# Layer norm, ReLU, adjacency-masked graph attention, residual add on eight batches

A Trainium2 kernel in raw Bass, and a series of changes to it. Each change is traced through the code, then its result is given.

The kernel handles 8 batches of 1024 rows as 8 tiles of 128 rows each, two batches (16 tiles) per trip, four trips in all: three in a `Fori` and a last one written after it. The sync engine loads `x` and `adj` and stores `o_sb`; gpsimd turns `adj` into an additive mask and normalises `x`; the tensor engine makes scores, transposes and aggregates in PSUM; the scalar engine runs the exponential and PSUM copies; the vector engine masks, applies the leaky slope and finishes each tile. Every engine runs its own stream, and counting semaphores order all shared buffers, several of them with a starting increment of one. The vector engine keeps the smallest masked score in `least`; a value below `FLAG_BELOW` means that `adj` held something other than 0 or 1, and every engine then repeats all batches in a flagged pass with four edge types.

## The reference

~~~python
import numpy as np
import jax
import jax.numpy as jnp
def _softmax(x, axis=-1):
    return jax.nn.softmax(x, axis=axis)
def _gelu(x):
    return jax.nn.gelu(x, approximate=True)
def _silu(x):
    return jax.nn.silu(x)
def _sigmoid(x):
    return jax.nn.sigmoid(x)
def _layernorm(x, axis=-1, eps=1e-05):
    m = jnp.mean(x, axis=axis, keepdims=True)
    v = jnp.var(x, axis=axis, keepdims=True)
    return (x - m) / jnp.sqrt(v + eps)
def _scatter_add(tgt, idx, src, axis=0):
    return tgt.at[idx].add(src)
def _segment_sum(src, seg, n):
    return jax.ops.segment_sum(src, seg, n)
kernel_name = 'mk_adj_preln_d1_adj_r2_30c0c3'
def setup_inputs(seed: int=0):
    np.random.seed(seed)
    _w = jnp.asarray
    def _rec_inputs():
        import jax
        import jax.numpy as jnp
        _gk = jax.random.key(seed)
        x = -0.0002422 + 1 * jax.random.normal(jax.random.fold_in(_gk, 1), (8, 1024, 128), jnp.float32)
        _a = jax.random.bernoulli(jax.random.fold_in(_gk, 2), 0.00195312, (8, 1024, 1024))
        adj = _a.astype(jnp.int32)
        return (x, adj)
    x, adj = _rec_inputs()
    def _L0_gnn_setup():
        import jax, jax.numpy as jnp
        import numpy as np
        NEG_INF = -9000000000000000.0
        LEAKY_SLOPE = 0.2
        key = jax.random.key(seed)
        k1, k2, k3, k4, k5, k6 = jax.random.split(key, 6)
        B, N, D = (256, 200, 128)
        hidden = jax.random.normal(k1, (B, N, D), dtype=jnp.float32)
        adj = jax.random.randint(k2, (B, N, N), 0, 5, dtype=jnp.int32)
        a0 = jax.random.normal(k3, (D,), dtype=jnp.float32)
        a1 = jax.random.normal(k4, (D,), dtype=jnp.float32)
        a2 = jax.random.normal(k5, (D,), dtype=jnp.float32)
        a3 = jax.random.normal(k6, (D,), dtype=jnp.float32)
        return {'hidden': hidden, 'adj': adj, 'a0': a0, 'a1': a1, 'a2': a2, 'a3': a3}
    _L0_gnn_all = _L0_gnn_setup()
    _L0_gnn_in = {k: v for k, v in _L0_gnn_all.items() if k in ('a0', 'a1', 'a2', 'a3')}
    del _L0_gnn_all
    return {'x': x, 'adj': adj, 'L0_gnn_a0': _L0_gnn_in['a0'], 'L0_gnn_a1': _L0_gnn_in['a1'], 'L0_gnn_a2': _L0_gnn_in['a2'], 'L0_gnn_a3': _L0_gnn_in['a3']}
def reference(x, adj, L0_gnn_a0, L0_gnn_a1, L0_gnn_a2, L0_gnn_a3):
    import jax
    import jax.numpy as jnp
    def _L0_gnn_ref(hidden, adj, a0, a1, a2, a3):
        import jax, jax.numpy as jnp
        import numpy as np
        NEG_INF = -9000000000000000.0
        LEAKY_SLOPE = 0.2
        def edge_score(a):
            s = jnp.einsum('bid,bjd->bij', hidden * a, hidden)
            return jax.nn.leaky_relu(s, LEAKY_SLOPE)
        e0, e1, e2, e3 = (edge_score(a0), edge_score(a1), edge_score(a2), edge_score(a3))
        alpha = jnp.where(adj == 1, e0, NEG_INF)
        alpha = jnp.where(adj == 2, e1, alpha)
        alpha = jnp.where(adj == 3, e2, alpha)
        alpha = jnp.where(adj == 4, e3, alpha)
        alpha = jax.nn.softmax(alpha, axis=-1)
        return jnp.matmul(alpha, hidden)
    h = jnp.maximum(_layernorm(x, axis=-1), 0.0)
    x = x + _L0_gnn_ref(h, adj, L0_gnn_a0, L0_gnn_a1, L0_gnn_a2, L0_gnn_a3)
    return x
_drawn_inputs = setup_inputs
def setup_inputs(seed=0):
    import zlib
    import numpy as np
    out = dict(_drawn_inputs(seed))
    spreads = {}
    factors = {}
    for name, (base, spread) in spreads.items():
        noise = np.random.default_rng([zlib.crc32(name.encode()), seed]).standard_normal(out[name].shape)
        drawn = base * np.exp(spread * noise) if base else spread * noise
        out[name] = jnp.asarray(drawn.astype(out[name].dtype))
    for name, factor in factors.items():
        out[name] = (out[name] * factor).astype(out[name].dtype)
    return out
~~~

## The kernel

This version passes the check below.

~~~python
from contextlib import ExitStack
import concourse.bass as bass
from concourse import mybir
F32 = mybir.dt.float32
BF16 = mybir.dt.bfloat16
I32 = mybir.dt.int32
U32 = mybir.dt.uint32
ALU = mybir.AluOpType
ACT = mybir.ActivationFunctionType
AX_X = mybir.AxisListType.X
P = 128
SLOPE = 0.2
EPS = 1e-5
BIG = 2.0 ** 90
FLAG_BELOW = -(2.0 ** 80)
def build(nc, x, adj, a0, a1, a2, a3, out):
    B, N, D = x.shape
    T = N // P
    BPI = 2
    K = BPI * T
    ITERS = B // BPI
    assert D == P and N == 1024 and B % BPI == 0
    HALF = N // 2
    ADJ_SLOTS = 4
    MASK_SLOTS = 4
    STORE = 4
    OUT_SLOTS = K // STORE
    STATS_STEPS, NORM_STEP, TURN_STEPS = (1, 2), 3, (4, 5)
    ctx = ExitStack()
    with ctx:
        def sb(name, shape, dt=F32):
            return ctx.enter_context(nc.sbuf_tensor(name, shape, dt))
        def ps(name, shape, dt=F32):
            return ctx.enter_context(nc.psum_tensor(name, shape, dt))
        def sem(name):
            return ctx.enter_context(nc.semaphore(name))
        ident = sb("ident", [P, P])
        neg_half = sb("neg_half", [P, T])
        a_col = sb("a_col", [P, 4])
        neg_a = sb("neg_a", [P, 4])
        x_sb = sb("x_sb", [P, 2, T, D])
        h_sb = sb("h_sb", [P, 2, T, D])
        hT = sb("hT", [P, 2, N])
        haT = sb("haT", [P, 4, N])
        stats = sb("stats", [P, T, 6])
        mv = sb("mv", [P, T, 2])
        neg_mean = sb("neg_mean", [P, T])
        var_eps = sb("var_eps", [P, T])
        rstd = sb("rstd", [P, T])
        adj_sb = sb("adj_sb", [P, ADJ_SLOTS, 2, N], I32)
        mask = sb("mask", [P, MASK_SLOTS, N], BF16)
        masked = sb("masked", [P, N])
        leaky = sb("leaky", [P, 2, N])
        prob = sb("prob", [P, 2, N])
        probT = sb("probT", [P, N])
        neg_max = sb("neg_max", [P, K])
        bias = sb("bias", [P, K])
        row_sum = sb("row_sum", [P, K])
        inv_sum = sb("inv_sum", [P, K])
        least = sb("least", [P, K])
        lane_least = sb("lane_least", [P, 1])
        all_least = sb("all_least", [1, 1])
        hit = sb("hit", [P, N], I32)
        flag = sb("flag", [1, 1], I32)
        o_sb = sb("o_sb", [P, OUT_SLOTS, STORE, D])
        scores = ps("scores", [P, 2, N])
        pT = ps("pT", [P, 2, HALF])
        agg = ps("agg", [P, D])
        turn = ps("turn", [P, HALF])
        a_loaded = sem("a_loaded")
        waits_taken = sem("waits_taken")
        x_loaded = [sem(f"x_loaded{i}") for i in range(2)]
        adj_loaded = [sem(f"adj_loaded{i}") for i in range(ADJ_SLOTS)]
        zeroed = sem("zeroed")
        ident_ready = sem("ident_ready")
        neg_a_ready = sem("neg_a_ready")
        stats_ready = sem("stats_ready")
        mv_ready = sem("mv_ready")
        moments_ready = sem("moments_ready")
        rstd_ready = sem("rstd_ready")
        normed = sem("normed")
        h_ready = sem("h_ready")
        turned = sem("turned")
        hT_ready = sem("hT_ready")
        haT_ready = sem("haT_ready")
        mask_ready = sem("mask_ready")
        scores_ready = sem("scores_ready")
        masked_ready = sem("masked_ready")
        bias_ready = sem("bias_ready")
        leaky_ready = sem("leaky_ready")
        prob_ready = sem("prob_ready")
        pT_ready = sem("pT_ready")
        probT_ready = sem("probT_ready")
        agg_ready = sem("agg_ready")
        inv_ready = sem("inv_ready")
        o_ready = sem("o_ready")
        least_ready = sem("least_ready")
        lane_least_ready = sem("lane_least_ready")
        lanes_turned = sem("lanes_turned")
        all_least_ready = sem("all_least_ready")
        hit_ready = sem("hit_ready")
        picked0 = sem("picked0")
        picked = sem("picked")
        compared = sem("compared")
        least_of_row = sem("least_of_row")
        flag_ready = sem("flag_ready")
        stored = [sem(f"stored{i}") for i in range(OUT_SLOTS)]
        x_v = x.rearrange("b (t p) d -> b p t d", p=P)
        out_v = out.rearrange("b (t p) d -> b p t d", p=P)
        adj_v = adj.rearrange("b (t p) n -> b p t n", p=P)
        def stand_alone(eng):
            eng.sem_inc(waits_taken, 1)
        with nc.Block() as block:
            @block.sync
            def _(eng):
                def load_x(b, slot):
                    eng.dma_start(x_sb[:, slot], x_v[b]).then_inc(x_loaded[slot], 16)
                def load_adj(b, t):
                    slot = t // 2 % ADJ_SLOTS
                    eng.dma_start(adj_sb[:, slot], adj_v[b, :, t:t + 2, :]).then_inc(adj_loaded[slot], 16)
                def store(b, q, slot, done):
                    eng.wait_ge(o_ready, done + 1)
                    eng.dma_start(out_v[b, :, STORE * q:STORE * (q + 1), :],
                                  o_sb[:, slot]).then_inc(stored[slot], 16)
                def store_of(it, q):
                    store(it * BPI + q * STORE // T, q % (T // STORE), q, it * K + (q + 1) * STORE)
                def body(it, last):
                    for k in range(0, K, 2):
                        if k % T == 0 and not (last and k):
                            eng.wait_ge(o_ready, it * K + k + 1)
                            load_x(it * BPI + k // T + 1, (k // T + 1) % 2)
                        ahead = k + 2 * ADJ_SLOTS
                        if not (last and ahead >= K):
                            eng.wait_ge(mask_ready, it * K + k + 2)
                            load_adj(it * BPI + ahead // T, ahead % T)
                        if k and k % STORE == 0:
                            store_of(it, k // STORE - 1)
                    store_of(it, OUT_SLOTS - 1)
                for s in stored:
                    eng.sem_inc(s, 1)
                load_x(0, 0)
                for i, a in enumerate((a0, a1, a2, a3)):
                    eng.dma_start(a_col[:, i:i + 1], a.rearrange("(d o) -> d o", o=1)).then_inc(a_loaded, 16)
                for s in range(ADJ_SLOTS):
                    load_adj(0, 2 * s)
                with eng.Fori(0, ITERS - 1) as it:
                    body(it, False)
                body(ITERS - 1, True)
                for s in stored:
                    eng.wait_ge(s, 16 * ITERS + 1)
                eng.wait_ge(flag_ready, 1)
                with eng.If(eng.value_load(flag[0:1, 0:1]) != 0):
                    with eng.Fori(0, B) as b:
                        eng.wait_ge(o_ready, (b + B) * T + 1)
                        load_x(b, 0)
                        eng.wait_ge(compared, b * T + 1)
                        for s in range(ADJ_SLOTS):
                            load_adj(b, 2 * s)
                        for q in range(T // STORE):
                            store(b, q, q, (b + B) * T + (q + 1) * STORE)
                    for q in range(T // STORE):
                        eng.wait_ge(stored[q], 16 * (ITERS + B) + 1)
            @block.gpsimd
            def _(eng):
                def convert(loads, k):
                    eng.wait_ge(adj_loaded[k // 2 % ADJ_SLOTS], 16 * loads)
                    stand_alone(eng)
                    eng.tensor_scalar(mask[:, k % MASK_SLOTS], adj_sb[:, k // 2 % ADJ_SLOTS, k % 2].bitcast(U32),
                                      -BIG, BIG, ALU.mult, ALU.add).then_inc(mask_ready, 1)
                def normalise(c, slot):
                    eng.wait_ge(mv_ready, (c + 1) * T)
                    stand_alone(eng)
                    eng.tensor_scalar(neg_mean[:, :], mv[:, :, 0], -1.0, 0.0, ALU.mult, ALU.add).then_inc(moments_ready, 1)
                    eng.tensor_scalar(var_eps[:, :], mv[:, :, 1], EPS, 1.0, ALU.add, ALU.mult).then_inc(moments_ready, 1)
                    eng.wait_ge(moments_ready, 2 * c + 2)
                    eng.tensor_tensor(rstd[:, :], var_eps[:, :], neg_half[:, :], ALU.pow).then_inc(rstd_ready, 1)
                    eng.wait_ge(rstd_ready, c + 1)
                    stand_alone(eng)
                    for t in range(T):
                        eng.tensor_scalar(h_sb[:, slot, t], x_sb[:, slot, t], neg_mean[:, t:t + 1], rstd[:, t:t + 1],
                                          ALU.add, ALU.mult).then_inc(normed, 1)
                    eng.wait_ge(normed, (c + 1) * T)
                    stand_alone(eng)
                    eng.tensor_scalar(h_sb[:, slot], h_sb[:, slot], 3.0e38, 0.0, ALU.min, ALU.max).then_inc(h_ready, 1)
                def body(it, last):
                    for k in range(K):
                        ahead = k + MASK_SLOTS
                        if not (last and ahead >= K):
                            eng.wait_ge(masked_ready, it * K + k + 1)
                            convert(it * (K // 2 // ADJ_SLOTS) + ahead // 2 // ADJ_SLOTS + 1, ahead)
                        if k % T == NORM_STEP and not (last and k > T):
                            c = it * BPI + k // T + 1
                            eng.wait_ge(agg_ready, (c - 1) * T + 1)
                            normalise(c, (k // T + 1) % 2)
                eng.memset(ident[:, :], 0.0).then_inc(zeroed, 1)
                eng.memset(neg_half[:, :], -0.5).then_inc(zeroed, 1)
                eng.wait_ge(zeroed, 2)
                eng.affine_select(out=ident[:, :], in_=ident[:, :], compare_op=ALU.not_equal, fill=1.0,
                                  base=0, pattern=[[-1, P]], channel_multiplier=1).then_inc(ident_ready, 1)
                normalise(0, 0)
                for k in range(MASK_SLOTS):
                    convert(1, k)
                with eng.Fori(0, ITERS - 1) as it:
                    body(it, False)
                body(ITERS - 1, True)
                eng.wait_ge(flag_ready, 1)
                with eng.If(eng.value_load(flag[0:1, 0:1]) != 0):
                    with eng.Fori(0, B) as b:
                        eng.wait_ge(agg_ready, (b + B) * T + 1)
                        normalise(b + B, 0)
            @block.tensor
            def _(eng):
                def turn_h(c, slot, half):
                    eng.wait_ge(h_ready, c + 1)
                    eng.wait_ge(hT_ready, 2 * c + half)
                    for j in range(T // 2):
                        ins = eng.transpose(turn[:, j * P:(j + 1) * P], h_sb[:, slot, half * T // 2 + j], ident[:, :])
                    ins.then_inc(turned, 1)
                def score(bank, slot, t, which):
                    for j in range(2):
                        ins = eng.matmul(scores[:, bank, j * HALF:(j + 1) * HALF], haT[:, which, t * P:(t + 1) * P],
                                         hT[:, slot, j * HALF:(j + 1) * HALF], start=True, stop=True)
                    ins.then_inc(scores_ready, 1)
                def score_tile(it, k):
                    if k % T == 0:
                        eng.wait_ge(hT_ready, 2 * (it * BPI + k // T) + 2)
                        eng.wait_ge(haT_ready, 2 * (it * BPI + k // T) + 2)
                    if k >= 2:
                        eng.wait_ge(masked_ready, it * K + k - 1)
                    score(k % 2, k // T % 2, k % T, k // T % 2)
                def turn_prob(g, src):
                    eng.wait_ge(prob_ready, g + 1)
                    for j in range(2):
                        for i in range(T // 2):
                            b = j * T // 2 + i
                            ins = eng.transpose(pT[:, j, i * P:(i + 1) * P], prob[:, src, b * P:(b + 1) * P], ident[:, :])
                        ins.then_inc(pT_ready, 1)
                def aggregate(g, slot):
                    eng.wait_ge(o_ready, g + 1)
                    for b in range(T):
                        if b % (T // 2) == 0:
                            eng.wait_ge(probT_ready, g * 2 + 1 + b // (T // 2))
                        ins = eng.matmul(agg[:, :], probT[:, b * P:(b + 1) * P], h_sb[:, slot, b],
                                         start=(b == 0), stop=(b == T - 1))
                    ins.then_inc(agg_ready, 1)
                def body(it, last):
                    for k in range(K):
                        turn_prob(it * K + k, k % 2)
                        if not (last and k + 2 >= K):
                            score_tile(it, k + 2)
                        aggregate(it * K + k, k // T)
                        if k % T in TURN_STEPS and not (last and k > T):
                            turn_h(it * BPI + k // T + 1, (k // T + 1) % 2, TURN_STEPS.index(k % T))
                eng.sem_inc(agg_ready, 1)
                eng.wait_ge(ident_ready, 1)
                for half in range(2):
                    turn_h(0, 0, half)
                score_tile(0, 0)
                score_tile(0, 1)
                with eng.Fori(0, ITERS - 1) as it:
                    body(it, False)
                body(ITERS - 1, True)
                eng.wait_ge(lane_least_ready, 1)
                eng.transpose(turn[0:1, 0:P], lane_least[:, :], ident[:, :]).then_inc(lanes_turned, 1)
                eng.wait_ge(flag_ready, 1)
                with eng.If(eng.value_load(flag[0:1, 0:1]) != 0):
                    with eng.Fori(0, B) as b:
                        for half in range(2):
                            turn_h(b + B, 0, half)
                        eng.wait_ge(hT_ready, 2 * (b + B) + 2)
                        eng.wait_ge(haT_ready, 2 * (b + B) + 2)
                        for t in range(T):
                            for a in range(4):
                                if a >= 2:
                                    eng.wait_ge(picked, 4 * (b * T + t) + a - 1)
                                score(a % 2, 0, t, a)
                            turn_prob((b + B) * T + t, 0)
                            aggregate((b + B) * T + t, 0)
            @block.scalar
            def _(eng):
                def copy_probT(g):
                    for j in range(2):
                        eng.wait_ge(pT_ready, g * 2 + j + 1)
                        nc.scalar.copy(probT[:, j * HALF:(j + 1) * HALF], pT[:, j]).then_inc(probT_ready, 1)
                def exponential(g, slot, col):
                    eng.wait_ge(leaky_ready, g + 1)
                    nc.scalar.activation(prob[:, slot], leaky[:, slot], ACT.Exp, bias=bias[:, col:col + 1], scale=-1.0,
                                         accum_out=row_sum[:, col:col + 1]).then_inc(prob_ready, 1)
                def copy_hT(c, slot, half):
                    eng.wait_ge(turned, c * 2 + half + 1)
                    nc.scalar.copy(hT[:, slot, half * HALF:(half + 1) * HALF], turn[:, :]).then_inc(hT_ready, 1)
                def body(it, last):
                    for k in range(K):
                        copy_probT(it * K + k)
                        if not (last and k + 1 >= K):
                            exponential(it * K + k + 1, (k + 1) % 2, (k + 1) % K)
                        if k % T in TURN_STEPS and not (last and k > T):
                            copy_hT(it * BPI + k // T + 1, (k // T + 1) % 2, TURN_STEPS.index(k % T))
                for half in range(2):
                    copy_hT(0, 0, half)
                exponential(0, 0, 0)
                with eng.Fori(0, ITERS - 1) as it:
                    body(it, False)
                body(ITERS - 1, True)
                eng.wait_ge(flag_ready, 1)
                with eng.If(eng.value_load(flag[0:1, 0:1]) != 0):
                    with eng.Fori(0, B) as b:
                        for half in range(2):
                            copy_hT(b + B, 0, half)
                        for t in range(T):
                            exponential((b + B) * T + t, 0, t)
                            copy_probT((b + B) * T + t)
            @block.vector
            def _(eng):
                def moments(c, slot, tiles):
                    for t in tiles:
                        eng.bn_stats(stats[:, t], x_sb[:, slot, t]).then_inc(stats_ready, 1)
                    eng.wait_ge(stats_ready, c * T + tiles[-1] + 1)
                    stand_alone(eng)
                    for t in tiles:
                        eng.bn_aggr(mv[:, t], stats[:, t]).then_inc(mv_ready, 1)
                def scale_hT(c, src, half, slots):
                    eng.wait_ge(hT_ready, c * 2 + half + 1)
                    for slot, a in slots:
                        ins = eng.tensor_scalar(haT[:, slot, half * HALF:(half + 1) * HALF],
                                                hT[:, src, half * HALF:(half + 1) * HALF],
                                                neg_a[:, a:a + 1], None, ALU.mult)
                    ins.then_inc(haT_ready, 1)
                def leaky_relu(g, slot, col):
                    eng.scalar_tensor_tensor(bias[:, col:col + 1], neg_max[:, col:col + 1], SLOPE, neg_max[:, col:col + 1],
                                             op0=ALU.mult, op1=ALU.min).then_inc(bias_ready, 1)
                    eng.scalar_tensor_tensor(leaky[:, slot], masked[:, :], SLOPE, masked[:, :],
                                             op0=ALU.mult, op1=ALU.min).then_inc(leaky_ready, 1)
                def mask_scores(it, k):
                    col = k % K
                    if k == K:
                        eng.wait_ge(least_ready, it + 2)
                    eng.wait_ge(leaky_ready, it * K + k)
                    eng.wait_ge(mask_ready, it * K + k + 1)
                    eng.wait_ge(scores_ready, it * K + k + 1)
                    stand_alone(eng)
                    eng.tensor_tensor_reduce(masked[:, :], mask[:, k % MASK_SLOTS], scores[:, k % 2], 1.0, 3.0e38, ALU.add,
                                             ALU.min, neg_max[:, col:col + 1]).then_inc(masked_ready, 1)
                    eng.wait_ge(masked_ready, it * K + k + 1)
                    if k >= 2:
                        eng.wait_ge(prob_ready, it * K + k - 1)
                    leaky_relu(it * K + k, k % 2, col)
                def finish(g, k, slot, x_slot, t, stores):
                    eng.wait_ge(prob_ready, g + 1)
                    eng.reciprocal(inv_sum[:, k:k + 1], row_sum[:, k:k + 1]).then_inc(inv_ready, 1)
                    eng.wait_ge(inv_ready, g + 1)
                    eng.wait_ge(agg_ready, g + 2)
                    if k % STORE == 0:
                        eng.wait_ge(stored[slot], stores * 16 + 1)
                    eng.scalar_tensor_tensor(o_sb[:, slot, k % STORE], agg[:, :], inv_sum[:, k:k + 1],
                                             x_sb[:, x_slot, t], op0=ALU.mult, op1=ALU.add).then_inc(o_ready, 1)
                def body(it, last):
                    for k in range(K):
                        if not (last and k + 2 >= K):
                            mask_scores(it, k + 2)
                        if k % T in STATS_STEPS and not (last and k > T):
                            slot = (k // T + 1) % 2
                            eng.wait_ge(x_loaded[slot], (it + k // T + 1) * 16)
                            n = T // len(STATS_STEPS)
                            i = STATS_STEPS.index(k % T)
                            moments(it * BPI + k // T + 1, slot, range(i * n, (i + 1) * n))
                        finish(it * K + k, k, k // STORE, k // T, k % T, it)
                        if k % T in TURN_STEPS and not (last and k > T):
                            scale_hT(it * BPI + k // T + 1, (k // T + 1) % 2, TURN_STEPS.index(k % T), [((k // T + 1) % 2, 0)])
                        if k == K - 3:
                            eng.wait_ge(least_ready, it + 1)
                            eng.tensor_tensor(least[:, :], least[:, :], neg_max[:, :], ALU.min).then_inc(least_ready, 1)
                eng.sem_inc(o_ready, 1)
                eng.sem_inc(compared, 1)
                eng.memset(least[:, :], 3.0e38).then_inc(least_ready, 1)
                eng.wait_ge(a_loaded, 64)
                eng.tensor_scalar(neg_a[:, :], a_col[:, :], -1.0, None, ALU.mult).then_inc(neg_a_ready, 1)
                eng.wait_ge(x_loaded[0], 16)
                moments(0, 0, range(T))
                eng.wait_ge(neg_a_ready, 1)
                for half in range(2):
                    scale_hT(0, 0, half, [(0, 0)])
                mask_scores(0, 0)
                mask_scores(0, 1)
                with eng.Fori(0, ITERS - 1) as it:
                    body(it, False)
                body(ITERS - 1, True)
                eng.wait_ge(least_ready, ITERS + 1)
                eng.tensor_reduce(lane_least[:, :], least[:, :], AX_X, ALU.min).then_inc(lane_least_ready, 1)
                eng.wait_ge(lanes_turned, 1)
                eng.tensor_reduce(all_least[:, :], turn[0:1, 0:P], AX_X, ALU.min).then_inc(all_least_ready, 1)
                eng.wait_ge(all_least_ready, 1)
                eng.tensor_scalar(flag[:, :], all_least[:, :], FLAG_BELOW, None, ALU.is_lt).then_inc(flag_ready, 1)
                eng.wait_ge(flag_ready, 1)
                with eng.If(eng.value_load(flag[0:1, 0:1]) != 0):
                    with eng.Fori(0, B) as b:
                        eng.wait_ge(x_loaded[0], (b + B // 2 + 1) * 16)
                        moments(b + B, 0, range(T))
                        for half in range(2):
                            scale_hT(b + B, 0, half, [(a, a) for a in range(4)])
                        for t in range(T):
                            slot = t // 2 % ADJ_SLOTS
                            eng.wait_ge(adj_loaded[slot], 16 * (b + 1 + B * T // 2 // ADJ_SLOTS))
                            eng.wait_ge(leaky_ready, (b + B) * T + t)
                            eng.memset(masked[:, :], BIG).then_inc(picked0, 1)
                            for a in range(4):
                                if a:
                                    eng.wait_ge(picked, 4 * (b * T + t) + a)
                                eng.tensor_scalar(hit[:, :], adj_sb[:, slot, t % 2], float(a + 1), None,
                                                  ALU.is_equal).then_inc(hit_ready, 1)
                                eng.wait_ge(hit_ready, 4 * (b * T + t) + a + 1)
                                if a == 0:
                                    eng.wait_ge(picked0, b * T + t + 1)
                                if a == 3:
                                    eng.sem_inc(compared, 1)
                                eng.wait_ge(scores_ready, B * T + 4 * (b * T + t) + a + 1)
                                stand_alone(eng)
                                eng.copy_predicated(masked[:, :], hit[:, :], scores[:, a % 2]).then_inc(picked, 1)
                            eng.wait_ge(picked, 4 * (b * T + t) + 4)
                            eng.tensor_reduce(neg_max[:, t:t + 1], masked[:, :], AX_X, ALU.min).then_inc(least_of_row, 1)
                            eng.wait_ge(least_of_row, b * T + t + 1)
                            leaky_relu(b, 0, t)
                            finish((b + B) * T + t, t, t // STORE, 0, t, b + ITERS)
_INS = ["x", "adj", "L0_gnn_a0", "L0_gnn_a1", "L0_gnn_a2", "L0_gnn_a3"]
def kernel(**inputs):
    import numpy as np
    import concourse.bacc as bacc
    from concourse.bass_utils import run_bass_kernel_spmd
    nc = bacc.Bacc("TRN2", target_bir_lowering=False, num_devices=1)
    arrays, args = {}, []
    for name in _INS:
        a = np.ascontiguousarray(inputs[name])
        arrays[f"in_{name}"] = a
        args.append(nc.dram_tensor(f"in_{name}", a.shape, mybir.dt.from_np(a.dtype), kind="ExternalInput").ap())
    shape = inputs["x"].shape
    args.append(nc.dram_tensor("out", shape, F32, kind="ExternalOutput").ap())
    build(nc, *args)
    r = run_bass_kernel_spmd(nc, [arrays], core_ids=[0])
    return r.results[0]["out"]
~~~

## The check

Each version is built for the chip and then run in the instruction-level simulator with its race detector on. The run must end, and the outputs must be finite and agree with the reference within bounds. A version can fail by a data race (a PSUM bank conflict among them), a semaphore race, a deadlock, NaN or inf, wrong values, a read of memory that it has not written, or a refusal by the build. The simulator fills memory that was never written with NaN and refuses most reads of bytes that still belong to an earlier tile.

## Change 1, to the kernel above

~~~diff
--- before.py
+++ after.py
@@ -119,7 +119,7 @@
                     slot = t // 2 % ADJ_SLOTS
                     eng.dma_start(adj_sb[:, slot], adj_v[b, :, t:t + 2, :]).then_inc(adj_loaded[slot], 16)
                 def store(b, q, slot, done):
-                    eng.wait_ge(o_ready, done + 1)
+                    eng.wait_ge(o_ready, done)
                     eng.dma_start(out_v[b, :, STORE * q:STORE * (q + 1), :],
                                   o_sb[:, slot]).then_inc(stored[slot], 16)
                 def store_of(it, q):
@@ -127,7 +127,7 @@
                 def body(it, last):
                     for k in range(0, K, 2):
                         if k % T == 0 and not (last and k):
-                            eng.wait_ge(o_ready, it * K + k + 1)
+                            eng.wait_ge(o_ready, it * K + k)
                             load_x(it * BPI + k // T + 1, (k // T + 1) % 2)
                         ahead = k + 2 * ADJ_SLOTS
                         if not (last and ahead >= K):
@@ -136,8 +136,6 @@
                         if k and k % STORE == 0:
                             store_of(it, k // STORE - 1)
                     store_of(it, OUT_SLOTS - 1)
-                for s in stored:
-                    eng.sem_inc(s, 1)
                 load_x(0, 0)
                 for i, a in enumerate((a0, a1, a2, a3)):
                     eng.dma_start(a_col[:, i:i + 1], a.rearrange("(d o) -> d o", o=1)).then_inc(a_loaded, 16)
@@ -147,19 +145,19 @@
                     body(it, False)
                 body(ITERS - 1, True)
                 for s in stored:
-                    eng.wait_ge(s, 16 * ITERS + 1)
+                    eng.wait_ge(s, 16 * ITERS)
                 eng.wait_ge(flag_ready, 1)
                 with eng.If(eng.value_load(flag[0:1, 0:1]) != 0):
                     with eng.Fori(0, B) as b:
-                        eng.wait_ge(o_ready, (b + B) * T + 1)
+                        eng.wait_ge(o_ready, (b + B) * T)
                         load_x(b, 0)
-                        eng.wait_ge(compared, b * T + 1)
+                        eng.wait_ge(compared, b * T)
                         for s in range(ADJ_SLOTS):
                             load_adj(b, 2 * s)
                         for q in range(T // STORE):
                             store(b, q, q, (b + B) * T + (q + 1) * STORE)
                     for q in range(T // STORE):
-                        eng.wait_ge(stored[q], 16 * (ITERS + B) + 1)
+                        eng.wait_ge(stored[q], 16 * (ITERS + B))
             @block.gpsimd
             def _(eng):
                 def convert(loads, k):
@@ -190,7 +188,7 @@
                             convert(it * (K // 2 // ADJ_SLOTS) + ahead // 2 // ADJ_SLOTS + 1, ahead)
                         if k % T == NORM_STEP and not (last and k > T):
                             c = it * BPI + k // T + 1
-                            eng.wait_ge(agg_ready, (c - 1) * T + 1)
+                            eng.wait_ge(agg_ready, (c - 1) * T)
                             normalise(c, (k // T + 1) % 2)
                 eng.memset(ident[:, :], 0.0).then_inc(zeroed, 1)
                 eng.memset(neg_half[:, :], -0.5).then_inc(zeroed, 1)
@@ -206,7 +204,7 @@
                 eng.wait_ge(flag_ready, 1)
                 with eng.If(eng.value_load(flag[0:1, 0:1]) != 0):
                     with eng.Fori(0, B) as b:
-                        eng.wait_ge(agg_ready, (b + B) * T + 1)
+                        eng.wait_ge(agg_ready, (b + B) * T)
                         normalise(b + B, 0)
             @block.tensor
             def _(eng):
@@ -236,7 +234,7 @@
                             ins = eng.transpose(pT[:, j, i * P:(i + 1) * P], prob[:, src, b * P:(b + 1) * P], ident[:, :])
                         ins.then_inc(pT_ready, 1)
                 def aggregate(g, slot):
-                    eng.wait_ge(o_ready, g + 1)
+                    eng.wait_ge(o_ready, g)
                     for b in range(T):
                         if b % (T // 2) == 0:
                             eng.wait_ge(probT_ready, g * 2 + 1 + b // (T // 2))
@@ -251,7 +249,6 @@
                         aggregate(it * K + k, k // T)
                         if k % T in TURN_STEPS and not (last and k > T):
                             turn_h(it * BPI + k // T + 1, (k // T + 1) % 2, TURN_STEPS.index(k % T))
-                eng.sem_inc(agg_ready, 1)
                 eng.wait_ge(ident_ready, 1)
                 for half in range(2):
                     turn_h(0, 0, half)
@@ -333,8 +330,6 @@
                                              op0=ALU.mult, op1=ALU.min).then_inc(leaky_ready, 1)
                 def mask_scores(it, k):
                     col = k % K
-                    if k == K:
-                        eng.wait_ge(least_ready, it + 2)
                     eng.wait_ge(leaky_ready, it * K + k)
                     eng.wait_ge(mask_ready, it * K + k + 1)
                     eng.wait_ge(scores_ready, it * K + k + 1)
@@ -349,9 +344,9 @@
                     eng.wait_ge(prob_ready, g + 1)
                     eng.reciprocal(inv_sum[:, k:k + 1], row_sum[:, k:k + 1]).then_inc(inv_ready, 1)
                     eng.wait_ge(inv_ready, g + 1)
-                    eng.wait_ge(agg_ready, g + 2)
+                    eng.wait_ge(agg_ready, g + 1)
                     if k % STORE == 0:
-                        eng.wait_ge(stored[slot], stores * 16 + 1)
+                        eng.wait_ge(stored[slot], stores * 16)
                     eng.scalar_tensor_tensor(o_sb[:, slot, k % STORE], agg[:, :], inv_sum[:, k:k + 1],
                                              x_sb[:, x_slot, t], op0=ALU.mult, op1=ALU.add).then_inc(o_ready, 1)
                 def body(it, last):
@@ -370,8 +365,6 @@
                         if k == K - 3:
                             eng.wait_ge(least_ready, it + 1)
                             eng.tensor_tensor(least[:, :], least[:, :], neg_max[:, :], ALU.min).then_inc(least_ready, 1)
-                eng.sem_inc(o_ready, 1)
-                eng.sem_inc(compared, 1)
                 eng.memset(least[:, :], 3.0e38).then_inc(least_ready, 1)
                 eng.wait_ge(a_loaded, 64)
                 eng.tensor_scalar(neg_a[:, :], a_col[:, :], -1.0, None, ALU.mult).then_inc(neg_a_ready, 1)
@@ -404,8 +397,7 @@
                             eng.wait_ge(leaky_ready, (b + B) * T + t)
                             eng.memset(masked[:, :], BIG).then_inc(picked0, 1)
                             for a in range(4):
-                                if a:
-                                    eng.wait_ge(picked, 4 * (b * T + t) + a)
+                                eng.wait_ge(picked, 4 * (b * T + t) + a)
                                 eng.tensor_scalar(hit[:, :], adj_sb[:, slot, t % 2], float(a + 1), None,
                                                   ALU.is_equal).then_inc(hit_ready, 1)
                                 eng.wait_ge(hit_ready, 4 * (b * T + t) + a + 1)
~~~

The change drops the starting increments of `stored`, `agg_ready`, `o_ready` and `compared`, lowers their waits by one, makes the `picked` wait unconditional, and removes the `least_ready` wait from `mask_scores`. Two things are to be checked: whether every wait on those four semaphores still stands for the work it guards, and whether the `least` update has read `neg_max` before `mask_scores` overwrites its first column.

`finish` adds one to `o_ready` and `aggregate` one to `agg_ready` per tile, so from zero these counts equal completed tiles. `store` waits for `it * K + (q + 1) * STORE`, the tiles of its slot and those before; `load_x` waits for `it * K + k`, `normalise` for `(c - 1) * T`, `aggregate` for `g`, `finish` for `g + 1`. Each is the number of tiles whose access must be over. A store adds 16, so `stores * 16` is exact, and `b * T` counts the compared tiles of earlier batches. These waits stand.

At `k == K - 3`, step 13, `eng.tensor_tensor(least[:, :], least[:, :], neg_max[:, :], ALU.min)` reads all 16 columns. Step 14 opens with `mask_scores(it, 16)`; `col` is 0, so `tensor_tensor_reduce` writes `neg_max[:, 0:1]`. It waits for `leaky_ready`, raised by tile 15's `leaky_relu` earlier in step 13, for gpsimd's `mask_ready` and for the tensor engine's `scores_ready`. None counts the `least` update; only `least_ready` does. From the first trip the write of column 0 is unordered against that read.

Verdict: it fails with a data race.

Result: the version failed with a data race.

~~~text
RaceCondition: Single-core race (core 0)
WRITE(neg_max) without proper synchronization with prior op READ(neg_max) which is DVE instruction #149, but this WRITE is only synchronized with DVE instructions through #148.
Prior Instruction I-2821 : DVE TensorTensor wait:S[least_ready]>=R[DVE_tmp_2530] out=[dt.float32@least_set:[[16, 128], [1, 16]]] in=[dt.float32@least_set:[[16, 128], [1, 16]], dt.float32@neg_max_set:[[16, 128], [1, 16]]] op=AluOpType.min  update:S[least_ready]++1
[cut]
~~~

## Change 2, to the kernel above

~~~diff
--- before.py
+++ after.py
@@ -119,7 +119,7 @@
                     slot = t // 2 % ADJ_SLOTS
                     eng.dma_start(adj_sb[:, slot], adj_v[b, :, t:t + 2, :]).then_inc(adj_loaded[slot], 16)
                 def store(b, q, slot, done):
-                    eng.wait_ge(o_ready, done + 1)
+                    eng.wait_ge(o_ready, done)
                     eng.dma_start(out_v[b, :, STORE * q:STORE * (q + 1), :],
                                   o_sb[:, slot]).then_inc(stored[slot], 16)
                 def store_of(it, q):
~~~

The change lowers by one the count of `o_ready` that `store` waits for before it issues its DMA from `o_sb`. Two things are to be checked: whether `finish` has written all four tiles of the `o_sb` slot before a `store` issued through `store_of` reads them, and whether the same order holds for the `store` calls of the flagged pass.

The vector engine starts `o_ready` at one with `eng.sem_inc(o_ready, 1)`, and `finish` adds one per tile. In trip 0, `store_of(0, 0)` passes `done` = 0·16 + 1·4 = 4. The wait for 4 is met by the start count and three finishes, tiles 0, 1 and 2. The DMA reads all of `o_sb[:, 0]`, four tiles of 128 columns.

Tile 3 is the missing one. Its `aggregate` waits for `o_ready` `g + 1` = 4, the very count that releases the store, and only after its eight matmuls can `finish` write `o_sb[:, 0, 3]`. Step 4's `mask_ready` wait on the sync engine asks for 6 masks, for which no tile past 1 has to be masked, so it does not hold the store until tile 3. No earlier trip has written that quarter, and the store reads bytes never written.

In the flagged pass `done` is `(b + B) * T + (q + 1) * STORE`, again against a start of one, so the fourth tile is missed there too. The main loop's first store comes earlier.

Verdict: it reads memory that it has not written, or goes out of bounds.

Result: the version read memory that it had not written, or went out of bounds.

~~~text
RuntimeError: Attempt to read data for sbuf tensor o_sb (id: 34) accessed memory that's partially uninitialized
~~~

## Change 3, to the kernel above

~~~diff
--- before.py
+++ after.py
@@ -349,9 +349,9 @@
                     eng.wait_ge(prob_ready, g + 1)
                     eng.reciprocal(inv_sum[:, k:k + 1], row_sum[:, k:k + 1]).then_inc(inv_ready, 1)
                     eng.wait_ge(inv_ready, g + 1)
-                    eng.wait_ge(agg_ready, g + 2)
+                    eng.wait_ge(agg_ready, g + 1)
                     if k % STORE == 0:
-                        eng.wait_ge(stored[slot], stores * 16 + 1)
+                        eng.wait_ge(stored[slot], stores * 16)
                     eng.scalar_tensor_tensor(o_sb[:, slot, k % STORE], agg[:, :], inv_sum[:, k:k + 1],
                                              x_sb[:, x_slot, t], op0=ALU.mult, op1=ALU.add).then_inc(o_ready, 1)
                 def body(it, last):
~~~

The change lowers by one the counts of `agg_ready` and `stored[slot]` that `finish` waits for before it writes `o_sb`. Two things are to be checked: whether the last matmul of tile `g` has written `agg` before `finish` reads it, and whether the earlier store DMA has finished reading the `o_sb` slot before `finish` overwrites it.

The tensor engine starts `agg_ready` at one with `eng.sem_inc(agg_ready, 1)`, and the last matmul of `aggregate(g)` brings it to g + 2. `finish` for tile 0 now waits for 1, which the start count alone meets. Its earlier waits are `prob_ready` 1, raised before the transposes and copies that feed the matmuls, and `inv_ready` 1, raised by the vector engine itself. The earlier `mask_scores(0, 2)` waits for `scores_ready` 3, and `score_tile(0, 2)` precedes `aggregate(0, 0)` in the tensor stream. Nothing orders the eight matmuls into `agg` before the vector read of `agg`.

`agg` is 512 bytes per partition, within one bank, on all four quadrants. The Trainium skill's PSUM page says that a TensorE write and a VectorE read on one bank and quadrant at once raise a collision and that the read can return wrong data.

The wait on `stored[slot]` is 16·it against a start of one. In trip 0 it is 0 for a slot that no store has read; it could matter no earlier than sixteen tiles after this read.

Verdict: it fails with a data race.

Result: the version failed with a data race.

~~~text
PsumBankConflict: PSUM bank conflict (core 0): DVE READ(agg) and the earlier PE WRITE(agg) both use PSUM bank 6, partitions 0-31, and nothing orders them: the earlier instruction is PE instruction #30 and engine DVE is only synchronized with PE instructions through #22. Two engines may not access one 2048-byte PSUM bank within the same 32-partition quadrant at the same time, reads included and whether or not their bytes overlap (here partitions 0-127 on PE and 0-127 on DVE): the bank is one single-ported RAM per partition and the hardware does not arbitrate. On trn2 the NEFF runs to completion and NRT reports TRAINIUM_NC_ERROR_TYPE_PSUM_COLLISION (NRT_EXEC_COMPLETED_WITH_ERR, code 1004), a colliding read can return corrupted data and a colliding Activation or DVE write is mostly dropped; measured for every pairing of a PE write, an Activation read or write and a DVE read or write in one block, clean across quadrants and across banks. Order the two with a semaphore wait, or put them on different banks. (neuron-cc's scheduler fences such pairs, in a pass concourse does not run; Tile serializes the accesses to each PSUM bank.)
[cut]
~~~

## Change 4, to the kernel above

This one passes the check and is taken as given; a later change starts from it.

~~~diff
--- before.py
+++ after.py
@@ -151,15 +151,15 @@
                 eng.wait_ge(flag_ready, 1)
                 with eng.If(eng.value_load(flag[0:1, 0:1]) != 0):
                     with eng.Fori(0, B) as b:
-                        eng.wait_ge(o_ready, (b + B) * T + 1)
+                        eng.wait_ge(o_ready, (b + B) * T)
                         load_x(b, 0)
-                        eng.wait_ge(compared, b * T + 1)
+                        eng.wait_ge(compared, b * T)
                         for s in range(ADJ_SLOTS):
                             load_adj(b, 2 * s)
                         for q in range(T // STORE):
                             store(b, q, q, (b + B) * T + (q + 1) * STORE)
                     for q in range(T // STORE):
-                        eng.wait_ge(stored[q], 16 * (ITERS + B) + 1)
+                        eng.wait_ge(stored[q], 16 * (ITERS + B))
             @block.gpsimd
             def _(eng):
                 def convert(loads, k):
~~~

## Change 5, on top of change 4

~~~diff
--- before.py
+++ after.py
@@ -119,7 +119,7 @@
                     slot = t // 2 % ADJ_SLOTS
                     eng.dma_start(adj_sb[:, slot], adj_v[b, :, t:t + 2, :]).then_inc(adj_loaded[slot], 16)
                 def store(b, q, slot, done):
-                    eng.wait_ge(o_ready, done + 1)
+                    eng.wait_ge(o_ready, done)
                     eng.dma_start(out_v[b, :, STORE * q:STORE * (q + 1), :],
                                   o_sb[:, slot]).then_inc(stored[slot], 16)
                 def store_of(it, q):
@@ -127,7 +127,7 @@
                 def body(it, last):
                     for k in range(0, K, 2):
                         if k % T == 0 and not (last and k):
-                            eng.wait_ge(o_ready, it * K + k + 1)
+                            eng.wait_ge(o_ready, it * K + k)
                             load_x(it * BPI + k // T + 1, (k // T + 1) % 2)
                         ahead = k + 2 * ADJ_SLOTS
                         if not (last and ahead >= K):
@@ -190,7 +190,7 @@
                             convert(it * (K // 2 // ADJ_SLOTS) + ahead // 2 // ADJ_SLOTS + 1, ahead)
                         if k % T == NORM_STEP and not (last and k > T):
                             c = it * BPI + k // T + 1
-                            eng.wait_ge(agg_ready, (c - 1) * T + 1)
+                            eng.wait_ge(agg_ready, (c - 1) * T)
                             normalise(c, (k // T + 1) % 2)
                 eng.memset(ident[:, :], 0.0).then_inc(zeroed, 1)
                 eng.memset(neg_half[:, :], -0.5).then_inc(zeroed, 1)
@@ -236,7 +236,7 @@
                             ins = eng.transpose(pT[:, j, i * P:(i + 1) * P], prob[:, src, b * P:(b + 1) * P], ident[:, :])
                         ins.then_inc(pT_ready, 1)
                 def aggregate(g, slot):
-                    eng.wait_ge(o_ready, g + 1)
+                    eng.wait_ge(o_ready, g)
                     for b in range(T):
                         if b % (T // 2) == 0:
                             eng.wait_ge(probT_ready, g * 2 + 1 + b // (T // 2))
@@ -251,7 +251,6 @@
                         aggregate(it * K + k, k // T)
                         if k % T in TURN_STEPS and not (last and k > T):
                             turn_h(it * BPI + k // T + 1, (k // T + 1) % 2, TURN_STEPS.index(k % T))
-                eng.sem_inc(agg_ready, 1)
                 eng.wait_ge(ident_ready, 1)
                 for half in range(2):
                     turn_h(0, 0, half)
@@ -349,9 +348,9 @@
                     eng.wait_ge(prob_ready, g + 1)
                     eng.reciprocal(inv_sum[:, k:k + 1], row_sum[:, k:k + 1]).then_inc(inv_ready, 1)
                     eng.wait_ge(inv_ready, g + 1)
-                    eng.wait_ge(agg_ready, g + 2)
+                    eng.wait_ge(agg_ready, g + 1)
                     if k % STORE == 0:
-                        eng.wait_ge(stored[slot], stores * 16 + 1)
+                        eng.wait_ge(stored[slot], stores * 16)
                     eng.scalar_tensor_tensor(o_sb[:, slot, k % STORE], agg[:, :], inv_sum[:, k:k + 1],
                                              x_sb[:, x_slot, t], op0=ALU.mult, op1=ALU.add).then_inc(o_ready, 1)
                 def body(it, last):
@@ -370,8 +369,6 @@
                         if k == K - 3:
                             eng.wait_ge(least_ready, it + 1)
                             eng.tensor_tensor(least[:, :], least[:, :], neg_max[:, :], ALU.min).then_inc(least_ready, 1)
-                eng.sem_inc(o_ready, 1)
-                eng.sem_inc(compared, 1)
                 eng.memset(least[:, :], 3.0e38).then_inc(least_ready, 1)
                 eng.wait_ge(a_loaded, 64)
                 eng.tensor_scalar(neg_a[:, :], a_col[:, :], -1.0, None, ALU.mult).then_inc(neg_a_ready, 1)
@@ -404,8 +401,7 @@
                             eng.wait_ge(leaky_ready, (b + B) * T + t)
                             eng.memset(masked[:, :], BIG).then_inc(picked0, 1)
                             for a in range(4):
-                                if a:
-                                    eng.wait_ge(picked, 4 * (b * T + t) + a)
+                                eng.wait_ge(picked, 4 * (b * T + t) + a)
                                 eng.tensor_scalar(hit[:, :], adj_sb[:, slot, t % 2], float(a + 1), None,
                                                   ALU.is_equal).then_inc(hit_ready, 1)
                                 eng.wait_ge(hit_ready, 4 * (b * T + t) + a + 1)
~~~

The change drops the starting increments of `agg_ready`, `o_ready` and `compared`, lowers most waits on them and the `stored` wait in `finish` by one, and makes the `picked` wait unconditional. Two things are to be checked: whether the `stored` wait in `finish` covers the whole earlier DMA read of `o_sb`, and whether gpsimd's `agg_ready` wait in the flagged pass can be met before each `normalise`.

`stored[slot]` keeps its start of one, so 16·it can be reached with 15 of the previous store's 16 engines counted. The wait alone does not cover the last engine. The first tile of slot q in trip it + 1 needs an `adj` load that the sync engine issues after that store: for q = 0 and 1 at steps 8 and 12 of trip it, behind stores at steps 4 and 8; for q = 2 and 3 in the next trip. Both transfers span 128 partitions, hence all 16 engines of one queue. The Trainium skill's DMA page says that within one engine's queue a completed later descriptor means an earlier one has finished reading. `convert` waits for that load's full 16, and `mask_ready` gates the tile, so `o_sb` has been read.

`agg_ready` now starts at zero and holds 64 after the main loop. The flagged pass asks for 65 before a `normalise` on which `aggregate` depends, so it could not be met. With `adj` drawn as 0 or 1, no mask is negative, `flag` is 0 and the pass is skipped. Main-loop counts are exact from zero.

Verdict: it passes the check.

Result: the version passed the check.

## Change 6, on top of change 5

~~~diff
--- before.py
+++ after.py
@@ -136,8 +136,6 @@
                         if k and k % STORE == 0:
                             store_of(it, k // STORE - 1)
                     store_of(it, OUT_SLOTS - 1)
-                for s in stored:
-                    eng.sem_inc(s, 1)
                 load_x(0, 0)
                 for i, a in enumerate((a0, a1, a2, a3)):
                     eng.dma_start(a_col[:, i:i + 1], a.rearrange("(d o) -> d o", o=1)).then_inc(a_loaded, 16)
@@ -147,7 +145,7 @@
                     body(it, False)
                 body(ITERS - 1, True)
                 for s in stored:
-                    eng.wait_ge(s, 16 * ITERS + 1)
+                    eng.wait_ge(s, 16 * ITERS)
                 eng.wait_ge(flag_ready, 1)
                 with eng.If(eng.value_load(flag[0:1, 0:1]) != 0):
                     with eng.Fori(0, B) as b:
@@ -206,7 +204,7 @@
                 eng.wait_ge(flag_ready, 1)
                 with eng.If(eng.value_load(flag[0:1, 0:1]) != 0):
                     with eng.Fori(0, B) as b:
-                        eng.wait_ge(agg_ready, (b + B) * T + 1)
+                        eng.wait_ge(agg_ready, (b + B) * T)
                         normalise(b + B, 0)
             @block.tensor
             def _(eng):
~~~

The change drops the starting increment of each `stored` semaphore and lowers by one the sync engine's `stored` wait after the main loop and gpsimd's `agg_ready` wait in the flagged pass. Two things are to be checked: whether every wait on `stored` matches a count that starts at zero, and whether `aggregate` has finished reading `h_sb` before the flagged pass's `normalise` overwrites it.

Each `store` adds 16 to `stored[slot]` and nothing else does now. In the main loop `finish` waits for `stores * 16` with `stores` = `it`: 0 in trip 0, when no store has read the slot, then exactly the stores of the earlier trips. The wait after the loop is 16·4 = 64, four stores per slot. In the flagged pass `finish` uses `b + ITERS`, the 4 + b stores already issued, and the closing wait is 16·12 = 192, all twelve. Every count asks for whole transfers and can be reached.

In the version it starts from, `agg_ready` begins at zero and gains one on the last matmul of each `aggregate`. Before flagged trip b it must hold `(b + B) * T`: 64 for b = 0, every main tile, and eight more per trip. The Trainium skill's TensorE page says that matmuls complete in program order, so that count also ends the earlier transposes and matmuls that read `h_sb[:, 0]`. `normalise(b + B, 0)` overwrites a slot with no reader left, and its wait needs no work of its own trip.

Verdict: it passes the check.

Result: the version passed the check.

## Change 7, to the kernel above

~~~diff
--- before.py
+++ after.py
@@ -159,7 +159,7 @@
                         for q in range(T // STORE):
                             store(b, q, q, (b + B) * T + (q + 1) * STORE)
                     for q in range(T // STORE):
-                        eng.wait_ge(stored[q], 16 * (ITERS + B) + 1)
+                        eng.wait_ge(stored[q], 16 * (ITERS + B))
             @block.gpsimd
             def _(eng):
                 def convert(loads, k):
@@ -190,7 +190,7 @@
                             convert(it * (K // 2 // ADJ_SLOTS) + ahead // 2 // ADJ_SLOTS + 1, ahead)
                         if k % T == NORM_STEP and not (last and k > T):
                             c = it * BPI + k // T + 1
-                            eng.wait_ge(agg_ready, (c - 1) * T + 1)
+                            eng.wait_ge(agg_ready, (c - 1) * T)
                             normalise(c, (k // T + 1) % 2)
                 eng.memset(ident[:, :], 0.0).then_inc(zeroed, 1)
                 eng.memset(neg_half[:, :], -0.5).then_inc(zeroed, 1)
~~~

The change lowers by one the closing `stored` count of the flagged pass and the `agg_ready` count that gpsimd's `body` waits for before `normalise`. Two things are to be checked: whether those `stored` waits hold until every store DMA has completed, and whether the last `aggregate` of the batch two earlier has read its `h_sb` slot before `normalise` overwrites it.

Inside the flagged pass each of the two slots ends at 1 + 16·(4 + 8) = 193, and the closing wait now asks for 192, one below the full count. That line lies under `eng.If`. `setup_inputs` draws `adj` as 0 or 1, so `mask` is `BIG` or 0, `least` is bounded below by ordinary scores, far above -2^80, and `flag` is 0. The stores that are issued are the main loop's, closed by `eng.wait_ge(s, 16 * ITERS + 1)`, the full 65.

`agg_ready` starts at one, so `(c - 1) * T` is met with the last `aggregate` of batch c - 2 still open. `normalise` waits first for `mv_ready` `(c + 1) * T`, all eight `bn_aggr` of batch c. The vector engine issues the last four at the second of `STATS_STEPS`, after `finish` of tile (c - 1)·8 + 1. That `finish` waited for `agg_ready` `g + 2` = (c - 1)·8 + 3, which means (c - 1)·8 + 2 tiles aggregated. Every reader of the old `h_sb` slot is thus done before gpsimd passes the `mv_ready` wait and writes.

Verdict: it passes the check.

Result: the version passed the check.
